# A change to a kernel

A Trainium2 kernel in raw Bass. Each change is traced through the code before it is run; then its result is given, and at the end why.

## The inputs

From the reference program:

~~~python
kernel_name = 'mk_xattn_ffn_d2_seqx_r4_db55a1'
~~~

The reference program's inputs, by name, type and shape:

~~~text
x: float32 [4, 1024, 256]
ctx_1024: float32 [4, 77, 256]
L0_xattn_Wg: float32 [256, 256]
L0_xattn_bg: float32 [256]
L0_xattn_Wo: float32 [256, 256]
L0_xattn_bo: float32 [256]
L0_ffn_W: float32 [8, 256, 256]
L0_ffn_b: float32 [8, 256]
L0_ffn_logits: float32 [8]
L0_ffn_u: float32 [8]
L1_xattn_Wq: float32 [256, 1024]
L1_xattn_Wk: float32 [256, 1024]
L1_xattn_Wv: float32 [256, 1024]
L1_xattn_Wo: float32 [1024, 256]
L1_ffn_w_gate: float32 [1024, 256]
L1_ffn_w_up: float32 [1024, 256]
L1_ffn_w_down: float32 [256, 1024]
~~~

## The kernel

This version passes the check below. Parts that the changes do not touch are left out, as marked.

~~~python
from contextlib import ExitStack
import concourse.bass as bass
from concourse import mybir
F32 = mybir.dt.float32
F32R = mybir.dt.float32r
BF16 = mybir.dt.bfloat16
F16 = mybir.dt.float16
U32 = mybir.dt.uint32
ALU = mybir.AluOpType
ACT = mybir.ActivationFunctionType
AX = mybir.AxisListType.X
P = 128
B, S, D = 4, 1024, 256
DC = D // P
NB = B * S // P
BPB = S // P
KEYS = 77
H, HD = 16, 64
HK = H * KEYS
NCH = -(-HK // P)
PAIRS = H // 2
BANK = 512
HEAD_GROUPS = ((0, 6), (6, 12), (12, 16))
T_GROUPS = ((0, 4), (4, 8), (8, 10))
OPS = 8
INNER = 1024
IC = INNER // P
EPS = 1e-5
MASKED = -3.0e38
MAGIC = 1.5 * 2.0 ** 23
OFFSET_16 = 1536.0
MAGIC_16 = 2.0 ** 23 + (0x6400 + OFFSET_16 - 1024)
QMAX = 127.0
CLIP = 1e-5
PADV = P - 1
def wait(eng, sem, count):
    if not (isinstance(count, int) and count <= 0):
        eng.wait_ge(sem, count)
def overlaps(j):
    return [p for p in range(PAIRS) if 2 * KEYS * p < P * (j + 1) and 2 * KEYS * (p + 1) > P * j]
def build(nc, x, cT_in, a_wg, a_bg, a_wo, a_bo, f_w, f_b, f_logits, f_u,
          b_wqT, b_wk, b_wv, b_wo, w_gateT, w_upT, w_downT, out):
    ctx = ExitStack()
    with ctx:
        def sem(name):
            return ctx.enter_context(nc.semaphore(name))
        def alloc(stack, name, shape, dt=F32):
            return stack.enter_context(nc.sbuf_tensor(name, shape, dt))
# ... lines 49 to 73 left out
            wtmp_b = alloc(ffn, "wtmp_b", [P, 2 * INNER], BF16)
        FFN_BYTES = 3 * 2 * INNER * 2 + 3 * 2 * INNER * 4 + 2 * INNER * 6
        assert FFN_BYTES <= (B - 1) * 2 * DC * HK * 4
        ab = ExitStack()
        m_all = alloc(ab, "m_all", [P, B, 2, DC, HK], F32R)
        m_hi, m_lo = m_all[:, :, 0], m_all[:, :, 1]
        vT = alloc(ab, "vT", [P, PAIRS, B, KEYS])
        wo1 = alloc(ab, "wo1", [P, PAIRS, D])
        mask_row = alloc(ab, "mask_row", [1, B, KEYS], BF16)
        pa = ExitStack()
        cT = alloc(pa, "cT", [P, DC, B * KEYS])
        nonzero = alloc(pa, "nonzero", [P, DC, B * KEYS], BF16)
        wg0 = alloc(pa, "wg0", [P, DC, D])
        wo0 = alloc(pa, "wo0", [P, DC, D])
        bg = alloc(pa, "bg", [P, DC])
        bo = alloc(pa, "bo", [KEYS, D])
        wv = alloc(pa, "wv", [P, DC, H * HD])
        wqT = alloc(pa, "wqT", [P, PAIRS, D])
        kT = alloc(pa, "kT", [P, PAIRS, B * KEYS])
        gate = alloc(pa, "gate", [P, DC, B * KEYS])
        gate_hi = alloc(pa, "gate_hi", [P, B, DC, KEYS + 1], F32R)
        gate_lo = alloc(pa, "gate_lo", [P, B, DC, KEYS + 1], F32R)
        cwo = alloc(pa, "cwo", [KEYS, D])
        cwo_hi = alloc(pa, "cwo_hi", [KEYS, B, D], F32R)
        cwo_lo = alloc(pa, "cwo_lo", [KEYS, B, D], F32R)
        logit = alloc(pa, "logit", [1, OPS])
        uni = alloc(pa, "uni", [1, OPS])
        pick = alloc(pa, "pick", [1, 8, OPS])
        picked = alloc(pa, "picked", [1, OPS], U32)
        wsel = alloc(pa, "wsel", [P, DC, D])
        wsel_hi = alloc(pa, "wsel_hi", [P, DC, D], F32R)
        wsel_lo = alloc(pa, "wsel_lo", [P, DC, D], F32R)
# ... lines 106 to 115 left out
        x2T_lo = alloc(pa, "x2T_lo", [P, 2, DC, P], F32R)
        nmax0 = alloc(pa, "nmax0", [P, 2, 1])
        den0 = alloc(pa, "den0", [P, 2, 1])
        rden0 = alloc(pa, "rden0", [P, 2, 1])
        e0 = alloc(pa, "e0", [P, 2, KEYS])
        e0T_hi = alloc(pa, "e0T_hi", [KEYS, 2, P], F32R)
        e0T_lo = alloc(pa, "e0T_lo", [KEYS, 2, P], F32R)
        pa.close()
        pb = ExitStack()
        pair_vT = alloc(pb, "pair_vT", [P, PAIRS, 2 * KEYS + 2 * PADV])
        vwo_hi = alloc(pb, "vwo_hi", [P, NCH, D], F32R)
        vwo_lo = alloc(pb, "vwo_lo", [P, NCH, D], F32R)
        e = alloc(pb, "e", [P, 2, NCH * P])
        nmax = alloc(pb, "nmax", [P, 2, H])
        den = alloc(pb, "den", [P, 2, H])
        rden = alloc(pb, "rden", [P, 2, H])
        pT_hi = alloc(pb, "pT_hi", [P, NCH, P], F32R)
        pT_lo = alloc(pb, "pT_lo", [P, NCH, P], F32R)
        stats3 = alloc(pb, "stats3", [P, 2, 6])
        meanvar3 = alloc(pb, "meanvar3", [P, 2, 2])
        var_eps3 = alloc(pb, "var_eps3", [P, 2, 1])
        rstd3 = alloc(pb, "rstd3", [P, 2, 1])
        shift3 = alloc(pb, "shift3", [P, 2, 1])
        xn3 = alloc(pb, "xn3", [P, 2, D])
        amax = alloc(pb, "amax", [P, 2, 1])
        r1 = alloc(pb, "r1", [P, 2, 1])
        pb.close()
        ab.close()
        alloc(ctx, "below", [P, FFN_BYTES // 4])
        q_t = alloc(ctx, "q_t", [P, 2, D])
        qT = alloc(ctx, "qT", [P, 2, DC, P], BF16)
        s_gate = alloc(ctx, "s_gate", [P, 4, 1])
        s_up = alloc(ctx, "s_up", [P, 4, 1])
        silu = alloc(ctx, "silu", [P, 2, INNER])
        h = alloc(ctx, "h", [P, 2, INNER])
        hmax = alloc(ctx, "hmax", [P, 2, 1])
        c2 = alloc(ctx, "c2", [P, 2, 1])
# ... lines 153 to 158 left out
        bank = [ctx.enter_context(nc.psum_tensor(f"bank{i}", [P, BANK], F32)) for i in range(8)]
# ... lines 160 to 165 left out
        prep_mm, prep_hi, prep_lo, sel_hi = (sem(n) for n in ("prep_mm", "prep_hi", "prep_lo", "sel_hi"))
# ... lines 167 to 173 left out
        b_stats, b_mv, b_eps, b_rstd, b_xn, b_T, b_Thi, b_Tlo, b_pv, b_x3 = (
            sem("b_" + n) for n in ("stats", "mv", "eps", "rstd", "xn", "T", "Thi", "Tlo", "pv", "x3"))
# ... lines 176 to 179 left out
        b_pT, b_pThi, b_pTlo = sem("b_pT"), sem("b_pThi"), sem("b_pTlo")
        e_pad, v_zero, v_pair, vw_mm, vw_hi, vw_lo = (sem(n) for n in ("e_pad", "v_zero", "v_pair", "vw_mm", "vw_hi", "vw_lo"))
# ... lines 182 to 186 left out
        c_gu = sem("c_gu")
        def pipeline(eng, step, depth, lead=0, first=0, last=NB):
            start = first + depth + 2
            count = (last - lead - start) // 2 * 2
            for t in range(first - lead, start):
                step(t, t % 2, lambda k, t=t: first <= t - k < last)
            with eng.Fori(0, count // 2) as i:
                t = i * 2 + start
                step(t, start % 2, lambda k: True)
                step(t + 1, (start + 1) % 2, lambda k: True)
            for t in range(start + count, last + depth):
                step(t, t % 2, lambda k, t=t: first <= t - k < last)
        def stage_b(eng, step, at_batch, last_batch=True):
            def two_steps(t):
                step(t, 1, lambda k: True)
                step(t + 1, 0, lambda k: True)
            for t in range(7):
                if t == 3:
                    at_batch(0)
                step(t, t % 2, lambda k, t=t: t >= k)
            with eng.Fori(0, 2) as i:
                two_steps(i * 2 + 7)
            with eng.Fori(0, B - 2) as b:
                at_batch(b + 1)
                with eng.Fori(0, BPB // 2) as i:
                    two_steps(b * BPB + i * 2 + BPB + 3)
            if last_batch:
                at_batch(B - 1)
            for t in range((B - 1) * BPB + 3, NB + 5):
                step(t, t % 2, lambda k, t=t: t - k < NB)
        def slot4(t, k):
            return slots4[(id4[0] - k) % 4]
        slots4, id4 = [0, 1, 2, 3], [0]
        def pipeline4(eng, step, depth, last=NB):
            start = -(-depth // 4) * 4
            for t in range(start):
# ... lines 223 to 228 left out
                    step(t + i, i % 2, lambda k: True)
            for t in range(last, last + depth):
                id4[0] = t % 4
                step(t, t % 2, lambda k, t=t: 0 <= t - k < last)
        def wait_apart(eng, *needs):
            counts = [(sem_, n if isinstance(n, int) else eng.compute_val(n)) for sem_, n in needs]
            eng.wait_ge(consts, 4)
            for sem_, n in counts:
                wait(eng, sem_, n)
        T_SUM = (B - 1) * BPB + 8
        def batch_of(g):
            return g // BPB
        def block(tile, g):
            return tile[:, bass.ds(g, 1), :].rearrange("p o d -> p (o d)")
        N_GATE, N_CWO, N_K, N_V, N_M = DC, B, PAIRS, PAIRS, 2 * H
        FIRST_CWO = N_GATE
        FIRST_K = FIRST_CWO + N_CWO
        FIRST_M = FIRST_K + N_K
        FIRST_V = FIRST_M + N_M
        N_PREP = FIRST_V + N_V
        def low_parts(n):
            return min(n, FIRST_K) + min(max(n - FIRST_M, 0), N_M)
        PREP_BANKS = 7
        blk = ctx.enter_context(nc.Block())
        @blk.sync
        def _(sp):
            sp.dma_start(cT[:, :, :], cT_in.rearrange("(c p) n -> p c n", p=P)).then_inc(ld_c, 16)
            sp.dma_start(wg0[:, :, :], a_wg.rearrange("(c p) n -> p c n", p=P)).then_inc(ld_a, 16)
            with nc.allow_non_contiguous_dma(reason="256 biases, once"):
                sp.dma_start(bg[:, :], a_bg.rearrange("(c p) -> p c", p=P)).then_inc(ld_a, 16)
            sp.dma_start(wo0[:, :, :], a_wo.rearrange("(c p) n -> p c n", p=P)).then_inc(ld_a, 16)
            sp.dma_start(bo[:, :], a_bo.rearrange("(o n) -> o n", o=1).broadcast_to([KEYS, D])).then_inc(ld_a, 16)
            sp.dma_start(logit[:, :], f_logits.rearrange("(o n) -> o n", o=1)).then_inc(ld_pick, 16)
            sp.dma_start(uni[:, :], f_u.rearrange("(o n) -> o n", o=1)).then_inc(ld_pick, 16)
            sp.dma_start(wk[:, :, :], b_wk.rearrange("(c p) n -> p c n", p=P)).then_inc(ld_k, 16)
            sp.dma_start(wqT[:, :, :], b_wqT.rearrange("(c p) n -> p c n", p=P)).then_inc(ld_q, 16)
            xb = x.rearrange("b (g p) d -> b p g d", p=P)
            sp.dma_start(xs[:, 0:BPB, :], xb[0]).then_inc(ld_x[0], 16)
            sp.dma_start(wv[:, :, :], b_wv.rearrange("(c p) n -> p c n", p=P)).then_inc(ld_v, 16)
            sp.dma_start(wo1[:, :, :], b_wo.rearrange("(c p) n -> p c n", p=P)).then_inc(ld_wo, 16)
            for b in range(1, B):
                sp.dma_start(xs[:, b * BPB:(b + 1) * BPB, :], xb[b]).then_inc(ld_x[b], 16)
            sp.wait_ge(picked_ok, 1)
            op = sp.value_load(picked[0:1, 0:1], min_val=0, max_val=OPS - 1)
            sp.dma_start(wsel[:, :, :], f_w[bass.ds(op, 1), :, :].rearrange("o (c p) n -> p (o c) n", p=P)).then_inc(ld_sel, 16)
            sp.dma_start(bsel[:, :], f_b[bass.ds(op, 1), :].broadcast_to([P, D])).then_inc(ld_sel, 16)
            sp.wait_ge(b_sc, 3 * (B - 1) * BPB)
            for n, src in (("g", w_gateT), ("u", w_upT), ("d", w_downT)):
                sp.dma_start(raw[n][:, :].rearrange("p (c n) -> p c n", n=src.shape[1]),
# ... lines 278 to 286 left out
        def _(pool):
            gp = nc.gpsimd
            gp.memset(ident[:, :], 0.0).then_inc(consts, 1)
            gp.memset(mhalf[:, :], -0.5).then_inc(consts, 1)
            gp.memset(ones[:, :], 1.0).then_inc(consts, 1)
            gp.memset(ones_b[:, :], 1.0).then_inc(consts, 1)
            pool.wait_ge(consts, 4)
            gp.affine_select(out=ident[:, :], in_=ident[:, :], compare_op=ALU.not_equal, fill=1.0, base=0,
                             pattern=[[-1, P]], channel_multiplier=1).then_inc(consts, 1)
            pool.wait_ge(consts, 5)
            gp.tensor_copy(ident_h[:, :], ident[:, :]).then_inc(consts, 1)
            def inverse_root(ready, mv, ve, rs, eps_done, done, free, g, par):
                wait_apart(pool, (ready, g + 1), *([(free, g - 1)] if free else []))
                gp.tensor_scalar(ve[:, par, :], mv[:, par, 1:2], EPS, 1.0, ALU.add, ALU.mult).then_inc(eps_done, 1)
                pool.wait_ge(eps_done, g + 1)
                gp.tensor_tensor(rs[:, par, :], ve[:, par, :], mhalf[:, :], ALU.pow).then_inc(done, 1)
            def norm_shift(mv, rs, sh, rstd_done, free, done, g, par):
                wait_apart(pool, (rstd_done, g + 1), (free, g - 1))
                gp.tensor_scalar(sh[:, par, :], mv[:, par, 0:1], rs[:, par, :], -1.0, ALU.mult, ALU.mult).then_inc(done, 1)
            def step_a(t, par, live):
                if live(7):
                    g = t - 7
                    pool.wait_ge(f_xn, g + 1)
                    if isinstance(g, int) and g == 0:
                        pool.wait_ge(ld_sel, 32)
                    gp.tensor_tensor(block(xs, g), block(xs, g), bsel[:, :], ALU.add).then_inc(f_bias, 1)
                if live(5):
                    inverse_root(f_mv, meanvar2, var_eps2, rstd2, f_eps, f_rstd, f_xn, t - 5, (par + 1) % 2)
                    norm_shift(meanvar2, rstd2, shift2, f_rstd, f_xn, f_shift, t - 5, (par + 1) % 2)
                if live(-1):
                    inverse_root(a_mv, meanvar, var_eps, rstd, a_eps, a_rstd, a_xn, t + 1, (par + 1) % 2)
                    norm_shift(meanvar, rstd, shift, a_rstd, a_xn, a_shift, t + 1, (par + 1) % 2)
            pipeline(pool, step_a, 9, lead=1)
            pool.drain().then_inc(phase, 1)
            pool.wait_ge(phase, 4)
            gp.memset(pair_vT[:, :, :], 0.0).then_inc(v_zero, 1)
            gp.memset(e[:, :, HK:NCH * P], 0.0).then_inc(e_pad, 1)
            pool.wait_ge(v_zero, 1)
            pool.wait_ge(e_pad, 1)
            def pair_values(b):
                for half in range(2):
                    rows = slice(half * HD, (half + 1) * HD)
                    at = PADV + half * KEYS
                    gp.tensor_copy(pair_vT[rows, :, at:at + KEYS],
                                   vT[rows, :, bass.ds(b, 1), :].rearrange("p c o k -> p c (o k)")).then_inc(v_pair, 1)
                    wait_apart(pool, (v_pair, 2 * b + half + 1))
            def step_b(t, par, live):
                if live(4):
                    inverse_root(n_mv, meanvar3, var_eps3, rstd3, n_eps, n_rstd, None, t - 4, par)
# ... lines 336 to 338 left out
                if live(2):
                    g, q = t - 2, par
                    for i, (h0, h1) in enumerate(HEAD_GROUPS):
                        pool.wait_ge(b_rden, 3 * g + i + 1)
                        eh = e[:, q, h0 * KEYS:h1 * KEYS].rearrange("p (h k) -> p h k", k=KEYS)
                        gp.tensor_tensor(eh, eh, rden[:, q, h0:h1].rearrange("p (h o) -> p h o", o=1).broadcast_to(
                            [P, h1 - h0, KEYS]), ALU.mult).then_inc(b_norm, 1)
                if isinstance(t, int) and t == T_SUM:
                    pool.wait_ge(w_abs, 1)
                    gp.partition_all_reduce(w_sum[:, :], abs_sum[:, :], P, bass.bass_isa.ReduceOp.add).then_inc(w_summed, 1)
            pair_values(0)
            stage_b(pool, step_b, lambda b: (pool.wait_ge(vw_mm, NCH * (b + 1)), pair_values(b + 1)), last_batch=False)
            pool.drain().then_inc(phase, 1)
            def step_c(t, par, live):
                if live(3):
                    g, q = t - 3, (par + 1) % 2
                    up = s_up[:, slot4(t, 3), :]
                    wait_apart(pool, (c_r2, g + 1), (c_hqf, g - 1))
                    gp.tensor_scalar(s_h[:, q, 0:1], r2[:, q, :], up, QMAX, ALU.mult, ALU.mult).then_inc(c_sh, 1)
                    wait_apart(pool, (c_sh, g + 1), (c_hT, g - 1))
                    gp.tensor_scalar(hq_f[:, q, :], h[:, q, :], s_h[:, q, 0:1], MAGIC_16, ALU.mult, ALU.add).then_inc(c_hqf, 1)
            pipeline4(pool, step_c, 6)
        @blk.tensor
        def _(pe):
            mm = nc.tensor.matmul
            def split_mm(o, a_hi, a_lo, c_hi, c_lo, start, stop):
                mm(o, a_hi, c_hi, start=start, stop=False)
                mm(o, a_hi, c_lo, start=False, stop=False)
                return mm(o, a_lo, c_hi, start=False, stop=stop)
# ... lines 368 to 373 left out
            def free_bank():
                if n >= PREP_BANKS:
                    pe.wait_ge(prep_hi, n - PREP_BANKS + 1)
                    pe.wait_ge(prep_lo, low_parts(n - PREP_BANKS + 1))
                return bank[n % PREP_BANKS]
            pe.wait_ge(ld_c, 16)
            pe.wait_ge(ld_a, 64)
            for eo in range(DC):
                o = free_bank()[:, 0:B * KEYS]
                for c in range(DC):
                    last = mm(o, wg0[:, c, eo * P:(eo + 1) * P], cT[:, c, :], start=c == 0, stop=c == DC - 1)
                last.then_inc(prep_mm, 1)
                n += 1
            for b in range(B):
                o = free_bank()[0:KEYS, 0:D]
                for c in range(DC):
                    last = mm(o, cT[:, c, b * KEYS:(b + 1) * KEYS], wo0[:, c, :], start=c == 0, stop=c == DC - 1)
                last.then_inc(prep_mm, 1)
                n += 1
            def project_context(w):
                nonlocal n
                for p in range(PAIRS):
                    o = free_bank()[:, 0:B * KEYS]
                    for c in range(DC):
                        last = mm(o, w[:, c, p * P:(p + 1) * P], cT[:, c, :], start=c == 0, stop=c == DC - 1)
                    last.then_inc(prep_mm, 1)
                    n += 1
            pe.wait_ge(ld_k, 16)
            project_context(wk)
            pe.wait_ge(ld_q, 16)
            for hh in range(H):
                rows = slice(HD * (hh % 2), HD * (hh % 2) + HD)
                pe.wait_ge(prep_hi, FIRST_K + hh // 2 + 1)
                for io in range(DC):
                    mm(free_bank()[:, 0:B * KEYS], wqT[rows, hh // 2, io * P:(io + 1) * P], kT[rows, hh // 2, :],
                       start=True, stop=True).then_inc(prep_mm, 1)
                    n += 1
            pe.wait_ge(ld_v, 16)
            project_context(wv)
            pe.wait_ge(prep_hi, N_PREP)
            pe.wait_ge(prep_lo, low_parts(N_PREP))
            pe.wait_ge(consts, 6)
            T1, SC, ET, PV, T2, FF = (bank[0], bank[6]), bank[1], bank[2], bank[3], (bank[4], bank[7]), bank[5]
            COPIES = 3
            def step_a(t, par, live):
                if live(7):
                    g, q = t - 7, (par + 1) % 2
                    pe.wait_ge(f_xn, g + 1)
                    wait(pe, f_Tlo, g - 1)
                    for c in range(DC):
                        last = nc.tensor.transpose(T2[q][:, c * P:(c + 1) * P], xn2[:, q, c * P:(c + 1) * P], ident[:, :])
                    last.then_inc(f_T, 1)
                if live(1):
                    g, q = t - 1, (par + 1) % 2
                    pe.wait_ge(a_xn, g + 1)
                    wait(pe, a_Tlo, g - 1)
                    for c in range(DC):
                        last = nc.tensor.transpose(T1[q][:, c * P:(c + 1) * P], xn[:, q, c * P:(c + 1) * P], ident[:, :])
                    last.then_inc(a_T, 1)
                if live(3):
                    g, q = t - 3, (par + 1) % 2
                    pe.wait_ge(a_exp, g + 1)
                    wait(pe, a_eTlo, g)
                    nc.tensor.transpose(ET[0:KEYS, 0:P], e0[:, q, :], ident[:, :]).then_inc(a_eT, 1)
                if live(8):
                    g, q = t - 8, par
                    pe.wait_ge(f_Tlo, g + 1)
                    wait(pe, f_x2, g)
                    if isinstance(g, int) and g == 0:
                        pe.wait_ge(sel_hi, 2)
                    for c in range(DC):
                        last = split_mm(FF[:, 0:D], x2T_hi[:, q, c, :], x2T_lo[:, q, c, :], wsel_hi[:, c, :],
                                        wsel_lo[:, c, :], c == 0, c == DC - 1)
                    last.then_inc(f_mm, 1)
                if live(2):
                    g, q = t - 2, par
                    pe.wait_ge(a_Tlo, g + 1)
                    wait(pe, a_exp, g)
                    b = batch_of(g)
                    for c in range(DC):
                        gates = [gt[:, bass.ds(b, 1), c, :].broadcast_to([P, COPIES, KEYS + 1]) for gt in (gate_hi, gate_lo)]
                        last = split_mm(SC[:, 0:COPIES * (KEYS + 1)], xT_hi[:, q, c, :], xT_lo[:, q, c, :],
                                        gates[0], gates[1], c == 0, c == DC - 1)
                    last.then_inc(a_sc, 1)
                if live(4):
                    g, q = t - 4, par
                    pe.wait_ge(a_eTlo, g + 1)
                    wait(pe, f_x1, g)
                    b = batch_of(g)
                    split_mm(PV[:, 0:D], e0T_hi[:, q, :], e0T_lo[:, q, :],
                             cwo_hi[:, bass.ds(b, 1), :].rearrange("p o d -> p (o d)"),
                             cwo_lo[:, bass.ds(b, 1), :].rearrange("p o d -> p (o d)"), True, True).then_inc(a_pv, 1)
            pipeline(pe, step_a, 9, lead=1)
            pe.drain().then_inc(phase, 1)
            pe.wait_ge(phase, 4)
            XT, SCB, PT, OB = bank[0], bank[1:4], bank[4:7], bank[7]
            def value_out(b):
                pe.wait_ge(v_pair, 2 * b + 2)
                for j in range(NCH):
                    if j < 3:
                        wait(pe, b_pTlo, 3 * BPB * b)
                        wait(pe, b_pThi, 3 * BPB * b)
                    else:
                        pe.wait_ge(vw_hi, NCH * b + j - 2)
                        pe.wait_ge(vw_lo, NCH * b + j - 2)
                    ps = overlaps(j)
                    for p in ps:
                        at = P * j - 2 * KEYS * p + PADV
                        last = mm(PT[j % 3][:, 0:D], pair_vT[:, p, at:at + P], wo1[:, p, :],
                                  start=p == ps[0], stop=p == ps[-1])
                    last.then_inc(vw_mm, 1)
                wait_apart(pe, (vw_hi, NCH * (b + 1)), (vw_lo, NCH * (b + 1)))
            def scores(g, q, b, i):
                h0, h1 = HEAD_GROUPS[i]
                w = (h1 - h0) * KEYS
                wait_apart(pe, (b_exp, 3 * g - 2 + i))
                mrow = mask_row[0:1, bass.ds(b, 1), :].broadcast_to([1, h1 - h0, KEYS])
                mm(SCB[i][:, 0:w], ones_b[0:1, :], mrow, start=True, stop=False)
                for c in range(DC):
                    ms = [m[:, bass.ds(b, 1), c, h0 * KEYS:h1 * KEYS].rearrange("p o d -> p (o d)") for m in (m_hi, m_lo)]
                    last = split_mm(SCB[i][:, 0:w], xT_hi[:, q, c, :], xT_lo[:, q, c, :], ms[0], ms[1], False, c == DC - 1)
                last.then_inc(b_sc, 1)
            def step_b(t, par, live):
                if live(2):
                    pe.wait_ge(b_Tlo, t - 1)
                    scores(t - 2, par, batch_of(t - 2), 0)
                if live(3):
                    g, q = t - 3, (par + 1) % 2
                    if isinstance(g, int) and g == 0:
                        pe.wait_ge(e_pad, 1)
                    wait(pe, b_pTlo, 3 * g)
                    for i, (j0, j1) in enumerate(T_GROUPS):
                        pe.wait_ge(b_norm, 3 * g + min(i + 2, 3))
# ... lines 507 to 520 left out
                if live(3):
                    g = t - 3
                    wait(pe, b_x3, g)
                    for i, (j0, j1) in enumerate(T_GROUPS):
                        pe.wait_ge(b_pTlo, 3 * g + 1 + i)
                        for j in range(j0, j1):
                            last = split_mm(OB[:, 0:D], pT_hi[:, j, :], pT_lo[:, j, :], vwo_hi[:, j, :], vwo_lo[:, j, :],
# ... lines 528 to 532 left out
            XQ, GU, HT, YB = bank[0], bank[1:5], [bank[i][:, :].bitcast(F16) for i in (5, 6)], bank[7]
# ... lines 534 to 537 left out
            def step_c(t, par, live):
                if live(1):
                    g, q = t - 1, (par + 1) % 2
                    pe.wait_ge(c_qt, g + 1)
                    wait(pe, c_qT, g)
                    for c in range(DC):
                        last = nc.tensor.transpose(XQ[:, c * P:(c + 1) * P], q_t[:, q, c * P:(c + 1) * P], ident[:, :])
                    last.then_inc(c_T, 1)
                if live(2):
                    g, q = t - 2, par
                    pe.wait_ge(c_qT, g + 1)
                    for i in range(4):
                        w, half = (wg, wu)[i % 2], i // 2
                        wait(pe, c_h, 2 * (g - 1) + half + 1)
                        for c in range(DC):
                            last = mm(GU[i][:, :], qT[:, q, c, :], w[:, c, half * BANK:(half + 1) * BANK],
                                      start=c == 0, stop=c == DC - 1)
                        last.then_inc(c_gu, 1)
                if live(4):
                    g, q = t - 4, par
                    pe.wait_ge(c_hqf, g + 1)
                    low = hq_f[:, q, :].bitcast(F16).rearrange("p (n two) -> p n two", two=2)[:, :, 0]
                    wait(pe, c_hqT, g - 1)
                    for j in range(IC):
                        last = nc.tensor.transpose(HT[q][:, j * P:(j + 1) * P], low[:, j * P:(j + 1) * P], ident_h[:, :])
                    last.then_inc(c_hT, 1)
                if live(5):
                    g, q = t - 5, (par + 1) % 2
                    pe.wait_ge(c_hqT, g + 1)
                    wait(pe, c_y, g)
                    for j in range(IC):
                        last = mm(YB[:, 0:D], hqT[:, q, j, :], wd[:, j, :], start=j == 0, stop=j == IC - 1)
                    last.then_inc(c_dn, 1)
            pipeline4(pe, step_c, 6)
        @blk.scalar
        def _(act):
# ... lines 574 to 582 left out
            def hi_part(n, o, src, **kw):
                act.wait_ge(prep_mm, n + 1)
                return sc.activation(o, src, ACT.Copy, **kw)
            n = 0
            act.wait_ge(ld_a, 64)
            for eo in range(DC):
                act.wait_ge(prep_mm, n + 1)
                sc.activation(gate[:, eo, :], bank[n % PREP_BANKS][:, 0:B * KEYS], ACT.Identity,
                              bias=bg[:, eo:eo + 1]).then_inc(prep_hi, 1)
                n += 1
            for eo in range(DC):
                act.wait_ge(prep_hi, eo + 1)
                sc.activation(gate_hi[:, :, eo, 0:KEYS], gate[:, eo, :].rearrange("p (b k) -> p b k", b=B),
                              ACT.Copy).then_inc(k_gate, 1)
            for b in range(B):
                act.wait_ge(cwo_ok, b + 1)
                sc.activation(cwo_hi[:, b, :], cwo[:, :], ACT.Copy).then_inc(prep_hi, 1)
                n += 1
            for p in range(PAIRS):
                hi_part(n, kT[:, p, :], bank[n % PREP_BANKS][:, 0:B * KEYS]).then_inc(prep_hi, 1)
                n += 1
            for hh in range(H):
                for io in range(DC):
                    hi_part(n, m_hi[:, :, io, hh * KEYS:(hh + 1) * KEYS],
                            bank[n % PREP_BANKS][:, 0:B * KEYS].rearrange("p (b k) -> p b k", b=B),
                            scale=HD ** -0.5).then_inc(prep_hi, 1)
                    n += 1
            for p in range(PAIRS):
                hi_part(n, vT[:, p, :, :].rearrange("p b k -> p (b k)"), bank[n % PREP_BANKS][:, 0:B * KEYS]).then_inc(prep_hi, 1)
                n += 1
            act.wait_ge(ld_sel, 32)
            sc.activation(wsel_hi[:, :, :], wsel[:, :, :], ACT.Copy).then_inc(sel_hi, 1)
            def take_hi(T_sem, bank_, dst, done, free, g, q, w):
                act.wait_ge(T_sem, g + 1)
                if free is not None:
                    wait(act, free, g - 1)
                sc.activation(dst[:, q, :, :].rearrange("p c n -> p (c n)"), bank_[:, 0:w], ACT.Copy).then_inc(done, 1)
            def normed(src, rs, sh, dst, ready, free, done, g, q):
                act.wait_ge(ready, g + 1)
                wait(act, free, g - 1)
                sc.activation(dst[:, q, :], src, ACT.Identity, scale=rs[:, q, :], bias=sh[:, q, :]).then_inc(done, 1)
            def step_a(t, par, live):
                if live(7):
                    normed(block(xs, t - 7), rstd2, shift2, xn2, f_shift, f_T, f_xn, t - 7, (par + 1) % 2)
                if live(1):
                    normed(block(xs, t - 1), rstd, shift, xn, a_shift, a_T, a_xn, t - 1, (par + 1) % 2)
                if live(3):
                    g, q = t - 3, (par + 1) % 2
                    act.wait_ge(a_nmax, g + 1)
                    wait(act, a_eT, g - 1)
                    wait(act, a_rden, g - 1)
                    sc.activation(e0[:, q, :], bank[1][:, 0:KEYS], ACT.Exp, bias=nmax0[:, q, :],
                                  accum_out=den0[:, q, :]).then_inc(a_exp, 1)
                if live(7):
                    take_hi(f_T, bank[(4, 7)[(par + 1) % 2]], x2T_hi, f_Thi, f_mm, t - 7, (par + 1) % 2, D)
                if live(1):
                    take_hi(a_T, bank[(0, 6)[(par + 1) % 2]], xT_hi, a_Thi, a_sc, t - 1, (par + 1) % 2, D)
                if live(3):
                    g, q = t - 3, (par + 1) % 2
                    act.wait_ge(a_eT, g + 1)
                    wait(act, a_pv, g - 1)
                    sc.activation(e0T_hi[:, q, :], bank[2][0:KEYS, 0:P], ACT.Copy).then_inc(a_eThi, 1)
            pipeline(act, step_a, 9, lead=1)
            act.drain().then_inc(phase, 1)
            act.wait_ge(phase, 4)
            def value_hi(b):
                for j in range(NCH):
                    act.wait_ge(vw_mm, NCH * b + j + 1)
                    if j == 0:
                        wait(act, b_pv, BPB * b)
                    sc.activation(vwo_hi[:, j, :], bank[4 + j % 3][:, 0:D], ACT.Copy).then_inc(vw_hi, 1)
            def exp_group(g, q, i):
                h0, h1 = HEAD_GROUPS[i]
                act.wait_ge(b_nmax, 3 * g + i + 1)
                for hh in range(h0, h1):
                    last = sc.activation(e[:, q, hh * KEYS:(hh + 1) * KEYS], bank[1 + i][:, (hh - h0) * KEYS:(hh - h0 + 1) * KEYS],
                                         ACT.Exp, bias=nmax[:, q, hh:hh + 1], accum_out=den[:, q, hh:hh + 1])
                last.then_inc(b_exp, 1)
            def step_b(t, par, live):
                if live(5):
                    normed(block(xs, t - 5), rstd3, shift3, xn3, n_shift, n_amax, n_xn, t - 5, (par + 1) % 2)
                if live(3):
                    g = t - 3
                    wait(act, b_pv, g)
                    for i, (j0, j1) in enumerate(T_GROUPS):
                        act.wait_ge(b_pT, 3 * g + i + 1)
                        sc.activation(pT_hi[:, j0:j1, :].rearrange("p c n -> p (c n)"), bank[4 + i][:, 0:(j1 - j0) * P],
                                      ACT.Copy).then_inc(b_pThi, 1)
                if live(2):
                    wait(act, b_pT, 3 * (t - 3))
# ... lines 673 to 717 left out
        def _(dve):
            v = nc.vector
            seq = [0]
            def chain(ins):
                seq[0] += 1
                ins.then_inc(dve_seq, 1)
                dve.wait_ge(dve_seq, seq[0])
# ... lines 725 to 740 left out
            for eo in range(DC):
                dve.wait_ge(k_gate, eo + 1)
                v.tensor_tensor(gate_lo[:, :, eo, 0:KEYS], gate[:, eo, :].rearrange("p (b k) -> p b k", b=B),
                                gate_hi[:, :, eo, 0:KEYS].bitcast(F32), ALU.subtract).then_inc(prep_lo, 1)
                n += 1
            dve.wait_ge(ld_a, 64)
            for b in range(B):
                dve.wait_ge(prep_mm, n + 1)
                v.tensor_tensor(cwo[:, :], bank[n % PREP_BANKS][0:KEYS, 0:D], bo[:, :], ALU.add).then_inc(cwo_ok, 1)
                dve.wait_ge(cwo_ok, b + 1)
                dve.wait_ge(prep_hi, n + 1)
                v.tensor_tensor(cwo_lo[:, b, :], cwo[:, :], cwo_hi[:, b, :].bitcast(F32), ALU.subtract).then_inc(prep_lo, 1)
                dve.wait_ge(prep_lo, n + 1)
                n += 1
            n += PAIRS
            for hh in range(H):
                for io in range(DC):
                    dve.wait_ge(prep_hi, n + 1)
                    v.scalar_tensor_tensor(out=m_lo[:, :, io, hh * KEYS:(hh + 1) * KEYS],
                                           in0=bank[n % PREP_BANKS][:, 0:B * KEYS].rearrange("p (b k) -> p b k", b=B),
                                           scalar=HD ** -0.5, in1=m_hi[:, :, io, hh * KEYS:(hh + 1) * KEYS].bitcast(F32),
                                           op0=ALU.mult, op1=ALU.subtract).then_inc(prep_lo, 1)
                    n += 1
            dve.wait_ge(sel_hi, 1)
            v.tensor_tensor(wsel_lo[:, :, :], wsel[:, :, :], wsel_hi[:, :, :].bitcast(F32), ALU.subtract).then_inc(sel_hi, 1)
            def normed(dst, src, mv, rs, rstd_sem, T_sem, done, g, q):
                dve.wait_ge(rstd_sem, g + 1)
                wait(dve, T_sem, g - 1)
                return v.tensor_scalar(dst[:, q, :], src, mv[:, q, 0:1], rs[:, q, :], ALU.subtract, ALU.mult).then_inc(done, 1)
            def take_lo(hi_sem, bank_, hi, lo, done, g, q):
                dve.wait_ge(hi_sem, g + 1)
                v.tensor_tensor(lo[:, q, :, :].rearrange("p c n -> p (c n)"), bank_[:, 0:D],
                                hi[:, q, :, :].rearrange("p c n -> p (c n)").bitcast(F32), ALU.subtract).then_inc(done, 1)
            def step_a(t, par, live):
                if live(3):
                    g, q = t - 3, (par + 1) % 2
                    dve.wait_ge(a_sc, g + 1)
                    wait(dve, a_exp, g - 1)
                    v.tensor_reduce(nmax0[:, q, :], bank[1][:, 0:KEYS], axis=AX, op=ALU.max, negate=True).then_inc(a_nmax, 1)
                if live(4):
                    g, q = t - 4, par
                    dve.wait_ge(a_eThi, g + 1)
                    wait(dve, a_pv, g - 1)
                    v.tensor_tensor(e0T_lo[:, q, :], bank[2][0:KEYS, 0:P], e0T_hi[:, q, :].bitcast(F32),
                                    ALU.subtract).then_inc(a_eTlo, 1)
                if live(9):
                    g = t - 9
                    dve.wait_ge(f_mm, g + 1)
                    dve.wait_ge(f_bias, g + 1)
                    v.tensor_tensor(block(xs, g), bank[5][:, 0:D], block(xs, g), ALU.add).then_inc(f_x2, 1)
                if live(8):
                    g, q = t - 8, par
                    wait(dve, f_mm, g - 1)
                    take_lo(f_Thi, bank[(4, 7)[q]], x2T_hi, x2T_lo, f_Tlo, g, q)
                if live(5):
                    g, q = t - 5, (par + 1) % 2
                    dve.wait_ge(a_pv, g + 1)
                    dve.wait_ge(a_rden, g + 1)
                    v.scalar_tensor_tensor(out=block(xs, g), in0=bank[3][:, 0:D], scalar=rden0[:, q, :], in1=block(xs, g),
                                           op0=ALU.mult, op1=ALU.add).then_inc(f_x1, 1)
                if live(2):
                    g, q = t - 2, par
                    wait(dve, a_sc, g - 1)
                    take_lo(a_Thi, bank[(0, 6)[q]], xT_hi, xT_lo, a_Tlo, g, q)
                if live(5):
                    g, q = t - 5, (par + 1) % 2
                    wait_apart(dve, (f_x1, g + 1))
                    v.bn_stats(stats2[:, q, :], block(xs, g)).then_inc(f_stats, 1)
                if live(-1):
                    g, q = t + 1, (par + 1) % 2
                    if isinstance(g, int) and g in (0, BPB):
                        for b in (0,) if g == 0 else range(1, B):
                            dve.wait_ge(ld_x[b], 16)
                    v.bn_stats(stats[:, q, :], block(xs, g)).then_inc(a_stats, 1)
                if live(5):
                    g, q = t - 5, (par + 1) % 2
                    wait_apart(dve, (f_stats, g + 1), (f_shift, g - 1))
                    v.bn_aggr(meanvar2[:, q, :], stats2[:, q, :]).then_inc(f_mv, 1)
                if live(-1):
                    g, q = t + 1, (par + 1) % 2
                    wait_apart(dve, (a_stats, g + 1), (a_shift, g - 1))
                    v.bn_aggr(meanvar[:, q, :], stats[:, q, :]).then_inc(a_mv, 1)
                if live(4):
                    g, q = t - 4, par
                    dve.wait_ge(a_exp, g + 1)
                    wait(dve, f_x1, g - 1)
                    v.reciprocal(rden0[:, q, :], den0[:, q, :]).then_inc(a_rden, 1)
            pipeline(dve, step_a, 9, lead=1)
            dve.drain().then_inc(phase, 1)
            dve.wait_ge(phase, 4)
            def value_lo(b):
                for j in range(NCH):
                    if j == 0:
                        wait(dve, b_pv, BPB * b)
                    dve.wait_ge(vw_hi, NCH * b + j + 1)
                    v.tensor_tensor(vwo_lo[:, j, :], bank[4 + j % 3][:, 0:D], vwo_hi[:, j, :].bitcast(F32),
                                    ALU.subtract).then_inc(vw_lo, 1)
            names = ("g", "u", "d")
            def weights(t):
                i = t - (T_SUM - 3)
                if 0 <= i < 3:
                    if i == 0:
                        dve.wait_ge(ld_ffn, 48)
                    v.tensor_reduce(abs_sum[:, i:i + 1], raw[names[i]][:, :], axis=AX, op=ALU.add, apply_absolute_value=True)
                    if i == 2:
                        v.memset(abs_sum[:, 3:4], 1.0).then_inc(w_abs, 1)
                i = t - (T_SUM + 1)
                if 0 <= i < 3:
                    if i == 0:
                        dve.wait_ge(w_summed, 1)
                        chain(v.tensor_scalar(w_mean[:, :], w_sum[:, :], 1.0 / (D * INNER), CLIP, ALU.mult, ALU.max))
                        chain(v.reciprocal(w_inv[:, :], w_mean[:, :]))
                        chain(v.tensor_scalar(w_mean[:, 3:4], w_mean[:, 2:3], 1.0 / QMAX, None, ALU.mult))
                    chain(v.tensor_scalar(wtmp[:, :], raw[names[i]][:, :], w_inv[:, i:i + 1], MAGIC, ALU.mult, ALU.add))
                    chain(v.tensor_scalar(wtmp_b[:, :], wtmp[:, :], MAGIC, 1.0, ALU.subtract, ALU.min))
                    v.tensor_scalar(wq_b[names[i]][:, :], wtmp_b[:, :], -1.0, None, ALU.max).then_inc(w_ready, 1)
            def head_max(g, q, i):
                h0, h1 = HEAD_GROUPS[i]
                dve.wait_ge(b_sc, 3 * g + i + 1)
                v.tensor_reduce(nmax[:, q, h0:h1], bank[1 + i][:, 0:(h1 - h0) * KEYS].rearrange("p (h k) -> p h k", k=KEYS),
                                axis=AX, op=ALU.max, negate=True).then_inc(b_nmax, 1)
            def head_reciprocal(g, q, i):
                h0, h1 = HEAD_GROUPS[i]
                dve.wait_ge(b_exp, 3 * g + i + 1)
                v.reciprocal(rden[:, q, h0:h1], den[:, q, h0:h1]).then_inc(b_rden, 1)
            def step_b(t, par, live):
                g2, q2 = t - 2, par
                if live(5):
                    g, q = t - 5, (par + 1) % 2
                    dve.wait_ge(n_xn, g + 1)
                    v.tensor_reduce(amax[:, q, :], xn3[:, q, :], axis=AX, op=ALU.max, apply_absolute_value=True).then_inc(n_amax, 1)
                if live(2):
                    wait(dve, b_exp, 3 * (g2 - 1))
# ... lines 874 to 969 left out
def kernel(**inputs):
# ... lines 971 to 973 left out
    def arr(name):
        return np.asarray(inputs[name])
    def head_major(w):
        return w.reshape(D, HD, H).transpose(0, 2, 1).reshape(D, H * HD)
# ... lines 978 to 988 left out
    aps = [nc.dram_tensor(n, a.shape, F32, kind="ExternalInput").ap() for n, a in arrays.items()]
    out = nc.dram_tensor("out_0", (B, S, D), F32, kind="ExternalOutput").ap()
# ... lines 991 to 993 left out
~~~

## The check

Each version is built for the chip and then run in the instruction-level simulator with its race detector on. The run must end, and the outputs must be finite and agree with the reference within bounds. A version can fail by a data race, a semaphore race, a deadlock, NaN or inf, wrong values, a read of memory that it has not written, or a refusal by the build. The simulator fills memory that was never written with NaN and refuses most reads of bytes that still belong to an earlier tile.

## Change 1, to the kernel above

~~~diff
--- before.py
+++ after.py
@@ -80,20 +80,31 @@
         vT = alloc(ab, "vT", [P, PAIRS, B, KEYS])
         wo1 = alloc(ab, "wo1", [P, PAIRS, D])
         mask_row = alloc(ab, "mask_row", [1, B, KEYS], BF16)
+        before = ExitStack()
+        wqT = alloc(before, "wqT", [P, PAIRS, D])
+        kT = alloc(before, "kT", [P, PAIRS, B * KEYS])
+        wv = alloc(before, "wv", [P, DC, H * HD])
+        wg0 = alloc(before, "wg0", [P, DC, D])
+        wo0 = alloc(before, "wo0", [P, DC, D])
+        bg = alloc(before, "bg", [P, DC])
+        bo = alloc(before, "bo", [KEYS, D])
+        nonzero = alloc(before, "nonzero", [P, DC, B * KEYS], BF16)
+        gate = alloc(before, "gate", [P, DC, B * KEYS])
+        cT = alloc(before, "cT", [P, DC, B * KEYS])
+        before.close()
+        values = ExitStack()
+        pair_vT = alloc(values, "pair_vT", [P, PAIRS, 2 * KEYS + 2 * PADV])
+        vwo_hi = alloc(values, "vwo_hi", [P, NCH, D], F32R)
+        vwo_lo = alloc(values, "vwo_lo", [P, NCH, D], F32R)
+        VALUE_BYTES = (PAIRS * (2 * KEYS + 2 * PADV) + 2 * NCH * D) * 4
+        PREP_BYTES = (2 * PAIRS * D + 3 * DC * H * HD // 2 + 0) * 0 + (PAIRS * D + PAIRS * B * KEYS + DC * H * HD + 2 * DC * D + DC + D
+                      + 2 * DC * B * KEYS) * 4 + DC * B * KEYS * 2
+        if PREP_BYTES > VALUE_BYTES:
+            alloc(values, "after_values", [P, -(-(PREP_BYTES - VALUE_BYTES) // 4)])
         pa = ExitStack()
-        cT = alloc(pa, "cT", [P, DC, B * KEYS])
-        nonzero = alloc(pa, "nonzero", [P, DC, B * KEYS], BF16)
-        wg0 = alloc(pa, "wg0", [P, DC, D])
-        wo0 = alloc(pa, "wo0", [P, DC, D])
-        bg = alloc(pa, "bg", [P, DC])
-        bo = alloc(pa, "bo", [KEYS, D])
-        wv = alloc(pa, "wv", [P, DC, H * HD])
-        wqT = alloc(pa, "wqT", [P, PAIRS, D])
-        kT = alloc(pa, "kT", [P, PAIRS, B * KEYS])
-        gate = alloc(pa, "gate", [P, DC, B * KEYS])
+        cwo = alloc(pa, "cwo", [KEYS, D])
         gate_hi = alloc(pa, "gate_hi", [P, B, DC, KEYS + 1], F32R)
         gate_lo = alloc(pa, "gate_lo", [P, B, DC, KEYS + 1], F32R)
-        cwo = alloc(pa, "cwo", [KEYS, D])
         cwo_hi = alloc(pa, "cwo_hi", [KEYS, B, D], F32R)
         cwo_lo = alloc(pa, "cwo_lo", [KEYS, B, D], F32R)
         logit = alloc(pa, "logit", [1, OPS])
@@ -122,9 +133,6 @@
         e0T_lo = alloc(pa, "e0T_lo", [KEYS, 2, P], F32R)
         pa.close()
         pb = ExitStack()
-        pair_vT = alloc(pb, "pair_vT", [P, PAIRS, 2 * KEYS + 2 * PADV])
-        vwo_hi = alloc(pb, "vwo_hi", [P, NCH, D], F32R)
-        vwo_lo = alloc(pb, "vwo_lo", [P, NCH, D], F32R)
         e = alloc(pb, "e", [P, 2, NCH * P])
         nmax = alloc(pb, "nmax", [P, 2, H])
         den = alloc(pb, "den", [P, 2, H])
@@ -140,6 +148,7 @@
         amax = alloc(pb, "amax", [P, 2, 1])
         r1 = alloc(pb, "r1", [P, 2, 1])
         pb.close()
+        values.close()
         ab.close()
         alloc(ctx, "below", [P, FFN_BYTES // 4])
         q_t = alloc(ctx, "q_t", [P, 2, D])
@@ -196,12 +205,12 @@
                 step(t + 1, (start + 1) % 2, lambda k: True)
             for t in range(start + count, last + depth):
                 step(t, t % 2, lambda k, t=t: first <= t - k < last)
-        def stage_b(eng, step, at_batch, last_batch=True):
+        def stage_b(eng, step, at_batch, batches=range(1, B)):
             def two_steps(t):
                 step(t, 1, lambda k: True)
                 step(t + 1, 0, lambda k: True)
             for t in range(7):
-                if t == 3:
+                if t == 3 and 0 in batches:
                     at_batch(0)
                 step(t, t % 2, lambda k, t=t: t >= k)
             with eng.Fori(0, 2) as i:
@@ -210,7 +219,7 @@
                 at_batch(b + 1)
                 with eng.Fori(0, BPB // 2) as i:
                     two_steps(b * BPB + i * 2 + BPB + 3)
-            if last_batch:
+            if B - 1 in batches:
                 at_batch(B - 1)
             for t in range((B - 1) * BPB + 3, NB + 5):
                 step(t, t % 2, lambda k, t=t: t - k < NB)
@@ -235,6 +244,7 @@
             eng.wait_ge(consts, 4)
             for sem_, n in counts:
                 wait(eng, sem_, n)
+        FIRST_VALUES = {3: range(0, 2), 4: range(2, 5), 5: range(5, 8), 6: range(8, NCH)}
         T_SUM = (B - 1) * BPB + 8
         def batch_of(g):
             return g // BPB
@@ -303,6 +313,8 @@
             def norm_shift(mv, rs, sh, rstd_done, free, done, g, par):
                 wait_apart(pool, (rstd_done, g + 1), (free, g - 1))
                 gp.tensor_scalar(sh[:, par, :], mv[:, par, 0:1], rs[:, par, :], -1.0, ALU.mult, ALU.mult).then_inc(done, 1)
+            pool.wait_ge(prep_mm, FIRST_V)
+            gp.memset(pair_vT[:, :, :], 0.0).then_inc(v_zero, 1)
             def step_a(t, par, live):
                 if live(7):
                     g = t - 7
@@ -319,9 +331,7 @@
             pipeline(pool, step_a, 9, lead=1)
             pool.drain().then_inc(phase, 1)
             pool.wait_ge(phase, 4)
-            gp.memset(pair_vT[:, :, :], 0.0).then_inc(v_zero, 1)
             gp.memset(e[:, :, HK:NCH * P], 0.0).then_inc(e_pad, 1)
-            pool.wait_ge(v_zero, 1)
             pool.wait_ge(e_pad, 1)
             def pair_values(b):
                 for half in range(2):
@@ -346,8 +356,7 @@
                 if isinstance(t, int) and t == T_SUM:
                     pool.wait_ge(w_abs, 1)
                     gp.partition_all_reduce(w_sum[:, :], abs_sum[:, :], P, bass.bass_isa.ReduceOp.add).then_inc(w_summed, 1)
-            pair_values(0)
-            stage_b(pool, step_b, lambda b: (pool.wait_ge(vw_mm, NCH * (b + 1)), pair_values(b + 1)), last_batch=False)
+            stage_b(pool, step_b, lambda b: (pool.wait_ge(vw_mm, NCH * (b + 1)), pair_values(b + 1)), batches=range(B - 1))
             pool.drain().then_inc(phase, 1)
             def step_c(t, par, live):
                 if live(3):
@@ -410,6 +419,23 @@
                     n += 1
             pe.wait_ge(ld_v, 16)
             project_context(wv)
+            def value_out(b, chunks=range(NCH), banks=(4, 5, 6)):
+                pe.wait_ge(v_pair, 2 * b + 2)
+                for j in chunks:
+                    if j < 3:
+                        wait(pe, b_pTlo, 3 * BPB * b)
+                        wait(pe, b_pThi, 3 * BPB * b)
+                    else:
+                        pe.wait_ge(vw_hi, NCH * b + j - 2)
+                        pe.wait_ge(vw_lo, NCH * b + j - 2)
+                    ps = overlaps(j)
+                    for p in ps:
+                        at = P * j - 2 * KEYS * p + PADV
+                        last = mm(bank[banks[j % 3]][:, 0:D], pair_vT[:, p, at:at + P], wo1[:, p, :],
+                                  start=p == ps[0], stop=p == ps[-1])
+                    last.then_inc(vw_mm, 1)
+                if NCH - 1 in chunks:
+                    wait_apart(pe, (vw_hi, NCH * (b + 1)), (vw_lo, NCH * (b + 1)))
             pe.wait_ge(prep_hi, N_PREP)
             pe.wait_ge(prep_lo, low_parts(N_PREP))
             pe.wait_ge(consts, 6)
@@ -463,26 +489,12 @@
                     split_mm(PV[:, 0:D], e0T_hi[:, q, :], e0T_lo[:, q, :],
                              cwo_hi[:, bass.ds(b, 1), :].rearrange("p o d -> p (o d)"),
                              cwo_lo[:, bass.ds(b, 1), :].rearrange("p o d -> p (o d)"), True, True).then_inc(a_pv, 1)
+                if isinstance(t, int) and t in FIRST_VALUES:
+                    value_out(0, FIRST_VALUES[t], (4, 5, 7))
             pipeline(pe, step_a, 9, lead=1)
             pe.drain().then_inc(phase, 1)
             pe.wait_ge(phase, 4)
             XT, SCB, PT, OB = bank[0], bank[1:4], bank[4:7], bank[7]
-            def value_out(b):
-                pe.wait_ge(v_pair, 2 * b + 2)
-                for j in range(NCH):
-                    if j < 3:
-                        wait(pe, b_pTlo, 3 * BPB * b)
-                        wait(pe, b_pThi, 3 * BPB * b)
-                    else:
-                        pe.wait_ge(vw_hi, NCH * b + j - 2)
-                        pe.wait_ge(vw_lo, NCH * b + j - 2)
-                    ps = overlaps(j)
-                    for p in ps:
-                        at = P * j - 2 * KEYS * p + PADV
-                        last = mm(PT[j % 3][:, 0:D], pair_vT[:, p, at:at + P], wo1[:, p, :],
-                                  start=p == ps[0], stop=p == ps[-1])
-                    last.then_inc(vw_mm, 1)
-                wait_apart(pe, (vw_hi, NCH * (b + 1)), (vw_lo, NCH * (b + 1)))
             def scores(g, q, b, i):
                 h0, h1 = HEAD_GROUPS[i]
                 w = (h1 - h0) * KEYS
@@ -621,6 +633,17 @@
                 act.wait_ge(ready, g + 1)
                 wait(act, free, g - 1)
                 sc.activation(dst[:, q, :], src, ACT.Identity, scale=rs[:, q, :], bias=sh[:, q, :]).then_inc(done, 1)
+            act.wait_ge(v_zero, 1)
+            act.wait_ge(prep_hi, N_PREP)
+            for half in range(2):
+                rows, at = slice(half * HD, (half + 1) * HD), PADV + half * KEYS
+                sc.activation(pair_vT[rows, :, at:at + KEYS], vT[rows, :, 0, :], ACT.Copy).then_inc(v_pair, 1)
+            def value_hi(b, chunks=range(NCH), banks=(4, 5, 6)):
+                for j in chunks:
+                    act.wait_ge(vw_mm, NCH * b + j + 1)
+                    if j == 0:
+                        wait(act, b_pv, BPB * b)
+                    sc.activation(vwo_hi[:, j, :], bank[banks[j % 3]][:, 0:D], ACT.Copy).then_inc(vw_hi, 1)
             def step_a(t, par, live):
                 if live(7):
                     normed(block(xs, t - 7), rstd2, shift2, xn2, f_shift, f_T, f_xn, t - 7, (par + 1) % 2)
@@ -642,15 +665,11 @@
                     act.wait_ge(a_eT, g + 1)
                     wait(act, a_pv, g - 1)
                     sc.activation(e0T_hi[:, q, :], bank[2][0:KEYS, 0:P], ACT.Copy).then_inc(a_eThi, 1)
+                if isinstance(t, int) and t in FIRST_VALUES:
+                    value_hi(0, FIRST_VALUES[t], (4, 5, 7))
             pipeline(act, step_a, 9, lead=1)
             act.drain().then_inc(phase, 1)
             act.wait_ge(phase, 4)
-            def value_hi(b):
-                for j in range(NCH):
-                    act.wait_ge(vw_mm, NCH * b + j + 1)
-                    if j == 0:
-                        wait(act, b_pv, BPB * b)
-                    sc.activation(vwo_hi[:, j, :], bank[4 + j % 3][:, 0:D], ACT.Copy).then_inc(vw_hi, 1)
             def exp_group(g, q, i):
                 h0, h1 = HEAD_GROUPS[i]
                 act.wait_ge(b_nmax, 3 * g + i + 1)
@@ -771,6 +790,13 @@
                 dve.wait_ge(hi_sem, g + 1)
                 v.tensor_tensor(lo[:, q, :, :].rearrange("p c n -> p (c n)"), bank_[:, 0:D],
                                 hi[:, q, :, :].rearrange("p c n -> p (c n)").bitcast(F32), ALU.subtract).then_inc(done, 1)
+            def value_lo(b, chunks=range(NCH), banks=(4, 5, 6)):
+                for j in chunks:
+                    if j == 0:
+                        wait(dve, b_pv, BPB * b)
+                    dve.wait_ge(vw_hi, NCH * b + j + 1)
+                    v.tensor_tensor(vwo_lo[:, j, :], bank[banks[j % 3]][:, 0:D], vwo_hi[:, j, :].bitcast(F32),
+                                    ALU.subtract).then_inc(vw_lo, 1)
             def step_a(t, par, live):
                 if live(3):
                     g, q = t - 3, (par + 1) % 2
@@ -825,16 +851,11 @@
                     dve.wait_ge(a_exp, g + 1)
                     wait(dve, f_x1, g - 1)
                     v.reciprocal(rden0[:, q, :], den0[:, q, :]).then_inc(a_rden, 1)
+                if isinstance(t, int) and t in FIRST_VALUES:
+                    value_lo(0, FIRST_VALUES[t], (4, 5, 7))
             pipeline(dve, step_a, 9, lead=1)
             dve.drain().then_inc(phase, 1)
             dve.wait_ge(phase, 4)
-            def value_lo(b):
-                for j in range(NCH):
-                    if j == 0:
-                        wait(dve, b_pv, BPB * b)
-                    dve.wait_ge(vw_hi, NCH * b + j + 1)
-                    v.tensor_tensor(vwo_lo[:, j, :], bank[4 + j % 3][:, 0:D], vwo_hi[:, j, :].bitcast(F32),
-                                    ALU.subtract).then_inc(vw_lo, 1)
             names = ("g", "u", "d")
             def weights(t):
                 i = t - (T_SUM - 3)
~~~

### Trace

1. Hunks in order.
- Allocation: `wqT`, `kT`, `wv`, `wg0`, `wo0`, `bg`, `bo`, `nonzero`, `gate`, `cT` go into stack `before`, which closes. `pair_vT`, `vwo_hi`, `vwo_lo` are laid over the same bytes in `values`, with filler `after_values`. `cwo` becomes the first tensor of `pa`.
- `pb` loses the three value tensors; `values.close()` is added.
- `stage_b`: `last_batch` becomes `batches`, default `range(1, B)`.
- `FIRST_VALUES` maps steps 3 to 6 to chunks 0–1, 2–4, 5–7, 8–9.
- Pool: the memset of `pair_vT` moves before stage a, behind `prep_mm`; its `v_zero` wait and `pair_values(0)` go.
- PE: `value_out` moves up and runs for batch 0 in `step_a`, banks 4, 5, 7.
- ACT: copies `vT` into `pair_vT`, increments `v_pair`; `value_hi` runs in `step_a`.
- DVE: `value_lo` runs in `step_a`.

2. Byte map, packed without padding. `wqT` 0–8192, `kT` to 18048, `wv` to 26240, `wg0` to 28288, `wo0` to 30336, `bg` to 30344, `bo` to 31368, `nonzero` to 32600, `gate` to 35064, `cT` to 37528. In `values`, `pair_vT` takes 8*408*4 = 13056, `vwo_hi` ends at 23296, `vwo_lo` at 33536. `PREP_BYTES` is 9074*4 + 1232 = 37528, so `after_values` holds 998 floats and `pa` begins at 37528. Packed, nothing meets `cwo`.

3. Does padding change that? `bg` is 8 bytes, and `nonzero` at 1232 is not a multiple of 32. With starts rounded to 32 bytes, `bo` starts at 30368, `nonzero` at 31392, `gate` at 32640, and `cT` spans 35104–37568. The filler still ends at 37528, so `cwo` would start at 37536. The last 32 bytes of `cT` would then lie under the first 32 of `cwo`. DVE writes `cwo` in preparation while PE still reads `cT` in `project_context(wv)`, and no wait there orders the two. The formula counts no padding. Whether the raw allocator rounds is not shown, so this stays possible.

4. Can the memset hit live operands? `pair_vT` covers all of `wqT` and `kT` up to byte 13056. FIRST_V = 2+4+8+32 = 46. `pool.wait_ge(prep_mm, FIRST_V)` is met at the last of the 32 M matmuls, the last readers of both. PE had waited `ld_q` and `prep_hi` for their writers. Closed.

5. Do the `vwo` writes hit live operands? `vwo_hi` covers the rest of `kT` and part of `wv`; ACT writes it after `vw_mm` 1, and PE issues that matmul after every preparation matmul. The Trainium skill's TensorE page says MATMULs complete in program order, so `wv` is free. `vwo_lo` covers `wg0`, `wo0`, `bg`, `bo`, `nonzero` and 936 bytes of `gate`. DVE writes after `vw_hi`, which follows ACT's uses of `bg` and `gate` and the PE's reads; its own reads of `bo` and `gate` are covered by PE's `prep_lo` wait, which `vw_hi` follows too. Packed, `cT` is untouched.

6. First fill of `pair_vT`. ACT waits `v_zero` 1 and `prep_hi` N_PREP = 54; its increments are 2+4+8+32+8 = 54, so `vT` is written. Each copy has source [64, 8, 77] and destination [64, 8, 77], fp32 SBUF, legal for ScalarE. PE waits `v_pair` 2, and the zeros are ordered through ACT's `v_zero` wait.

7. Could `v_pair` be met by other increments? ACT gives 1 and 2. Pool's batch 1 first waits `vw_mm` 10, which follows PE's wait on `v_pair` 2. Pool's own waits are then for 3 and 4. No ambiguity. The same chain orders Pool's later writes after its memset.

8. Banks. Stage a uses 0, 1, 2, 3, 6 up to t=6; `T2` (4, 7) starts at t=7 and `FF` (5) at t=8. At t=3 chunks 0, 1 go to 4, 5; at t=4 chunk 2 to 7, then 3 to bank 4 after `vw_hi` and `vw_lo` 1, and 4 to bank 5 after 2. At t=5 chunks 5, 6, 7 need 3, 4, 5; at t=6 chunks 8, 9 need 6, 7. PE then waits for 10 on both semaphores before t=7. ACT reads before DVE by `vw_hi`. PE's `prep_hi` and `prep_lo` waits free banks 4 and 5. Any earlier use of bank 7 is in left-out lines.

9. Deadlock? At t=3 PE issues its `a_eT` transpose, `a_T` and `a_sc` before `value_out`, so ACT can finish the step's ordinary work and reach `value_hi`; DVE then reaches `value_lo`. At t=5 chunk 7 needs count 5, given by t=4. At t=6 the final wait for 10 needs only ACT and DVE work that follows matmuls already issued. No cycle. Steps -1 to 10 are static, so each chunk occurs once.

10. Batch 0 in `stage_b`: default `range(1, B)` skips only `at_batch(0)` and keeps the last; Pool's `range(B - 1)` runs 0, 1, 2. Counts match `NCH * (b + 1)`.

11. The other operand of the moved matmul is `wo1[:, p, :]`. Its writer is `sp.dma_start(wo1[:, :, :], ...).then_inc(ld_wo, 16)`, issued after `xs` batch 0 and `wv`. Which wait precedes the new read at t=3? The printed PE waits are `ld_c`, `ld_a`, `ld_k`, `ld_q`, `ld_v`, then `prep_hi`, `prep_lo`, `consts`, then those of `step_a`; `value_out` adds only `v_pair`. None waits on `ld_wo` itself.

12. Could another load cover it? `ld_v` belongs to an earlier DMA. DVE waits later `ld_x` semaphores only at g = 8, which is t = 7, after the reads at 3 to 6. The Trainium skill's DMA page says that completion is not FIFO per issuing engine. The old call sat behind the phase wait, in stage b; whether a wait on `ld_wo` lies in a left-out line cannot be seen. The change adds or moves no such wait.

13. SBUF growth is at most about 4 KiB where `pb` was the larger; the total cannot be formed.

14. Weighing: semaphores, banks and step order close. Two places stay open, each possibly an unordered access: the earlier read of `wo1` without any printed `ld_wo` wait, and the unpadded size that could let `cwo` touch the tail of `cT`. Both would be reported as a race before any value is compared. The forecast is a data race, with real doubt because a waiting line may be among those not printed.

Verdict before the run: it fails with a data race (chance of passing: 42 in 100).

### Result

The version read memory that it had not written, or went out of bounds.

~~~text
RuntimeError: Attempt to read data for sbuf tensor cT (id: 48) accessed memory that's potentially conflicting with
  - cwo (line 48, 
~~~

## Trying a fix

Step 3 found it: the read of `cT` meets `cwo`, the neighbour 32-byte starts predict; the message is cut. `PREP_BYTES` must count each tensor's rounding, so the filler clears `cT` whatever follows. Step 11's read likely lacks its load too, so the patch adds the `ld_wo` wait.

~~~diff
--- before.py
+++ after.py
@@ -98,6 +98,7 @@
         vwo_lo = alloc(values, "vwo_lo", [P, NCH, D], F32R)
         VALUE_BYTES = (PAIRS * (2 * KEYS + 2 * PADV) + 2 * NCH * D) * 4
-        PREP_BYTES = (2 * PAIRS * D + 3 * DC * H * HD // 2 + 0) * 0 + (PAIRS * D + PAIRS * B * KEYS + DC * H * HD + 2 * DC * D + DC + D
-                      + 2 * DC * B * KEYS) * 4 + DC * B * KEYS * 2
+        PREP_BYTES = sum(-(-size // 64) * 64 for size in (
+            PAIRS * D * 4, PAIRS * B * KEYS * 4, DC * H * HD * 4, DC * D * 4, DC * D * 4, DC * 4, D * 4,
+            DC * B * KEYS * 2, DC * B * KEYS * 4, DC * B * KEYS * 4))
         if PREP_BYTES > VALUE_BYTES:
             alloc(values, "after_values", [P, -(-(PREP_BYTES - VALUE_BYTES) // 4)])
@@ -420,4 +421,5 @@
             pe.wait_ge(ld_v, 16)
             project_context(wv)
+            pe.wait_ge(ld_wo, 16)
             def value_out(b, chunks=range(NCH), banks=(4, 5, 6)):
                 pe.wait_ge(v_pair, 2 * b + 2)
~~~

Rounded to 64 bytes, `PREP_BYTES` is 37696, past the 37568 at which `cT` ends under 32-byte starts, so `cwo` begins clear of it. The region grows by 168 bytes, a small risk against a total that is not printed. The new wait is met by one load that SP issues before any wait of its own, so it cannot deadlock. Left-out uses of `nonzero` or bank 7 remain the main doubt. Chance of passing: 77 in 100.

The patched version passed the check.

The run confirms that counting rounded sizes removes the refused read; no chip ran the patched version. The sum cures the fault and gives up 168 bytes by count; the start granularity stays unprinted, and sizing the filler from the allocator's own addresses, where they can be read, would avoid the sum. The `ld_wo` wait guesses at left-out lines and may be order beyond need, though it keeps the early chunks.

## Why change 1 failed

The deciding rule is the check's: most reads of bytes that belong to another tensor are refused, this one among them. Before the change both tensors lived in `pa` together and could not overlap.

A chip would be harmed (not run): at n = 9, `free_bank` waits `prep_hi` 3, hence after the first `cwo` write, and PE then multiplies the overwritten tail of batch 3's columns.

The trace in hindsight. Step 3 left rounding as "possible", and step 14 gave the `ld_wo` doubt equal standing and called both a race. The check refuses most reads of another tensor's bytes, this one included, which makes this overlap a refused read. Asking why a hand-written byte sum should match the allocator would have raised it to the leading fault.

Step 3's "no wait there orders the two" is false: from n = 9 on, and so in all of `project_context(wv)`, `prep_hi` puts PE's `cT` reads after the first `cwo` write, so wrong data is certain given the overlap.

Step 5 omits that `vwo_lo` (23296–33536) also covers the end of `wv` (to 26240); the `vw_mm` then `vw_hi` chain closes that too.

On the `wo1` suspicion of steps 11 and 12: the first failure names `cT` and `cwo`, and the patched version passes with both hunks together. An earlier wait may stand in a left-out line.

To carry over. When a change lays one stack of tensors over another and sizes the filler by a hand-written byte sum, add each tensor at its rounded size, small or odd-sized ones above all, and compare the last tensor's end with the first start after the filler. Where the tensor after the filler has written bytes that an earlier one has yet to read, the check refuses most such reads; an overlay written only after the last read of those bytes, and ordered behind it by a wait or a drain, is allowed.
